# Second layer-norm statistics for the first twelve tiles moved into the tail of the first expert pass; add-back reordered inside the turn

A Trainium2 kernel in raw Bass, reviewed for correctness before it was run.

## The reference

~~~python
import numpy as np
import jax
import jax.numpy as jnp
def _softmax(x, axis=-1):
    return jax.nn.softmax(x, axis=axis)
def _gelu(x):
    return jax.nn.gelu(x, approximate=True)
def _silu(x):
    return jax.nn.silu(x)
def _sigmoid(x):
    return jax.nn.sigmoid(x)
def _layernorm(x, axis=-1, eps=1e-05):
    m = jnp.mean(x, axis=axis, keepdims=True)
    v = jnp.var(x, axis=axis, keepdims=True)
    return (x - m) / jnp.sqrt(v + eps)
def _scatter_add(tgt, idx, src, axis=0):
    return tgt.at[idx].add(src)
def _segment_sum(src, seg, n):
    return jax.ops.segment_sum(src, seg, n)
kernel_name = 'mk_macaron_d1_jaxref_r8_dc1da6'
def setup_inputs(seed: int=0):
    np.random.seed(seed)
    _w = jnp.asarray
    def _L0_attn_setup():
        import jax, jax.numpy as jnp
        import numpy as np
        HEAD_DIM = 64
        N_HEADS = 16
        BASE = 10000.0
        SCALES = (1.0, 4.0, 16.0)
        def _avg_cos_sin(T, head_dim, base, scales):
            pos = jnp.arange(T, dtype=jnp.float32)
            i = jnp.arange(head_dim // 2, dtype=jnp.float32)
            coss, sins = ([], [])
            for s in scales:
                freqs = 1.0 / (base * s) ** (2.0 * i / head_dim)
                ang = pos[:, None] * freqs[None, :]
                coss.append(jnp.cos(ang))
                sins.append(jnp.sin(ang))
            return (jnp.mean(jnp.stack(coss), 0), jnp.mean(jnp.stack(sins), 0))
        def _rope(x, cos, sin):
            xe = x[..., 0::2]
            xo = x[..., 1::2]
            re = xe * cos - xo * sin
            ro = xe * sin + xo * cos
            return jnp.stack([re, ro], axis=-1).reshape(x.shape)
        key = jax.random.key(seed)
        ks = jax.random.split(key, 5)
        B, T, D = (2, 256, 128)
        s = 1.0 / np.sqrt(D)
        return {'x': jax.random.normal(ks[0], (B, T, D), dtype=jnp.float32), 'Wq': jax.random.normal(ks[1], (D, N_HEADS * HEAD_DIM), dtype=jnp.float32) * s, 'Wk': jax.random.normal(ks[2], (D, N_HEADS * HEAD_DIM), dtype=jnp.float32) * s, 'Wv': jax.random.normal(ks[3], (D, N_HEADS * HEAD_DIM), dtype=jnp.float32) * s, 'Wo': jax.random.normal(ks[4], (N_HEADS * HEAD_DIM, D), dtype=jnp.float32) * s}
    _L0_attn_in = _L0_attn_setup()
    def _L0_ffn_setup():
        import jax, jax.numpy as jnp
        import numpy as np
        H, E, DFF = (128, 8, 512)
        key = jax.random.key(seed)
        ks = jax.random.split(key, 7)
        s = lambda *shape: 1.0 / np.sqrt(shape[-2] if len(shape) > 1 else shape[-1])
        x = jax.random.normal(ks[0], (2, 256, H), dtype=jnp.float32)
        Wr = jax.random.normal(ks[1], (H, E), dtype=jnp.float32) * (1.0 / np.sqrt(H))
        br = jnp.zeros((E,), dtype=jnp.float32)
        W1 = jax.random.normal(ks[2], (E, H, DFF), dtype=jnp.float32) * (1.0 / np.sqrt(H))
        b1 = jnp.zeros((E, DFF), dtype=jnp.float32)
        W2 = jax.random.normal(ks[3], (E, DFF, H), dtype=jnp.float32) * (1.0 / np.sqrt(DFF))
        b2 = jnp.zeros((E, H), dtype=jnp.float32)
        return {'x': x, 'Wr': Wr, 'br': br, 'W1': W1, 'b1': b1, 'W2': W2, 'b2': b2}
    _L0_ffn_in = _L0_ffn_setup()
    _d = {'L0_attn_x': _L0_attn_in['x'], 'L0_attn_Wq': _L0_attn_in['Wq'], 'L0_attn_Wk': _L0_attn_in['Wk'], 'L0_attn_Wv': _L0_attn_in['Wv'], 'L0_attn_Wo': _L0_attn_in['Wo'], 'L0_ffn_Wr': _L0_ffn_in['Wr'], 'L0_ffn_br': _L0_ffn_in['br'], 'L0_ffn_W1': _L0_ffn_in['W1'], 'L0_ffn_b1': _L0_ffn_in['b1'], 'L0_ffn_W2': _L0_ffn_in['W2'], 'L0_ffn_b2': _L0_ffn_in['b2']}
    _x0 = _d['L0_attn_x']
    _d['L0_attn_x'] = jax.random.normal(jax.random.fold_in(jax.random.key(seed), 1), (16, 256, 128), dtype=_x0.dtype)
    del _x0
    return _d
def reference(L0_attn_x, L0_attn_Wq, L0_attn_Wk, L0_attn_Wv, L0_attn_Wo, L0_ffn_Wr, L0_ffn_br, L0_ffn_W1, L0_ffn_b1, L0_ffn_W2, L0_ffn_b2):
    def _L0_attn_ref(x, Wq, Wk, Wv, Wo):
        import jax, jax.numpy as jnp
        import numpy as np
        HEAD_DIM = 64
        N_HEADS = 16
        BASE = 10000.0
        SCALES = (1.0, 4.0, 16.0)
        def _avg_cos_sin(T, head_dim, base, scales):
            pos = jnp.arange(T, dtype=jnp.float32)
            i = jnp.arange(head_dim // 2, dtype=jnp.float32)
            coss, sins = ([], [])
            for s in scales:
                freqs = 1.0 / (base * s) ** (2.0 * i / head_dim)
                ang = pos[:, None] * freqs[None, :]
                coss.append(jnp.cos(ang))
                sins.append(jnp.sin(ang))
            return (jnp.mean(jnp.stack(coss), 0), jnp.mean(jnp.stack(sins), 0))
        def _rope(x, cos, sin):
            xe = x[..., 0::2]
            xo = x[..., 1::2]
            re = xe * cos - xo * sin
            ro = xe * sin + xo * cos
            return jnp.stack([re, ro], axis=-1).reshape(x.shape)
        B, T, D = x.shape
        H, hd = (N_HEADS, HEAD_DIM)
        q = (x @ Wq).reshape(B, T, H, hd).transpose(0, 2, 1, 3)
        k = (x @ Wk).reshape(B, T, H, hd).transpose(0, 2, 1, 3)
        v = (x @ Wv).reshape(B, T, H, hd).transpose(0, 2, 1, 3)
        cos, sin = _avg_cos_sin(T, hd, BASE, SCALES)
        q = _rope(q, cos, sin)
        k = _rope(k, cos, sin)
        scale = 1.0 / np.sqrt(hd).astype(np.float32)
        attn = jax.nn.softmax(jnp.einsum('bhqd,bhkd->bhqk', q, k) * scale, axis=-1)
        out = jnp.einsum('bhqk,bhkd->bhqd', attn, v)
        out = out.transpose(0, 2, 1, 3).reshape(B, T, H * hd)
        return out @ Wo
    def _L0_ffn_ref(x, Wr, br, W1, b1, W2, b2):
        import jax, jax.numpy as jnp
        import numpy as np
        H, E, DFF = (128, 8, 512)
        B, S, Hd = x.shape
        n_exp = W1.shape[0]
        xt = x.reshape(-1, Hd)
        logits = xt @ Wr + br
        probs = jax.nn.softmax(logits, axis=-1)
        gate = jnp.max(probs, axis=-1)
        idx = jnp.argmax(probs, axis=-1)
        h1 = jnp.maximum(jnp.einsum('th,ehf->etf', xt, W1) + b1[:, None, :], 0.0)
        ye = jnp.einsum('etf,efh->eth', h1, W2) + b2[:, None, :]
        onehot = jax.nn.one_hot(idx, n_exp, dtype=xt.dtype)
        y = jnp.einsum('te,eth->th', onehot, ye) * gate[:, None]
        return y.reshape(B, S, Hd)
    x = L0_attn_x
    x = x + 0.5 * _L0_ffn_ref(_layernorm(x, axis=-1), L0_ffn_Wr, L0_ffn_br, L0_ffn_W1, L0_ffn_b1, L0_ffn_W2, L0_ffn_b2)
    x = x + _L0_attn_ref(_layernorm(x, axis=-1), L0_attn_Wq, L0_attn_Wk, L0_attn_Wv, L0_attn_Wo)
    x = x + 0.5 * _L0_ffn_ref(_layernorm(x, axis=-1), L0_ffn_Wr, L0_ffn_br, L0_ffn_W1, L0_ffn_b1, L0_ffn_W2, L0_ffn_b2)
    return x
_drawn_inputs = setup_inputs
def setup_inputs(seed=0):
    import zlib
    import numpy as np
    out = dict(_drawn_inputs(seed))
    spreads = {'L0_ffn_br': (0.0, 0.1), 'L0_ffn_b1': (0.0, 0.271), 'L0_ffn_b2': (0.0, 0.1)}
    factors = {}
    for name, (base, spread) in spreads.items():
        noise = np.random.default_rng([zlib.crc32(name.encode()), seed]).standard_normal(out[name].shape)
        drawn = base * np.exp(spread * noise) if base else spread * noise
        out[name] = jnp.asarray(drawn.astype(out[name].dtype))
    for name, factor in factors.items():
        out[name] = (out[name] * factor).astype(out[name].dtype)
    return out
~~~

## The kernel before

This version passed the check below.

Parts that the change does not touch are left out, as marked.

~~~python
from contextlib import ExitStack
import concourse.bass as bass
from concourse import mybir
F32 = mybir.dt.float32
F32R = mybir.dt.float32r
I32 = mybir.dt.int32
U32 = mybir.dt.uint32
ALU = mybir.AluOpType
ACT = mybir.ActivationFunctionType
AX = mybir.AxisListType
P = 128
BATCH, SEQ, D = 16, 256, 128
HEADS, HEAD = 16, 64
EXPERTS, DFF = 8, 512
TILES = BATCH * SEQ // P
QT = SEQ // P
PARTS = 2
PT = TILES // PARTS
NGP = PT + EXPERTS
NG = PARTS * NGP
FC = DFF // P
HALF = HEADS // 2
PAIRS = HALF // 2
EPS = 1e-5
ROW = 4
RING = 4
C_ID, C_LOW, C_ONE = 0, P, 2 * P
C_ROPE = 3 * P
C_DESC = C_ROPE + 4 * QT * HEAD
C_THR = C_DESC + EXPERTS
C_TIX = C_THR + PT
C_ALL = C_TIX + NGP
def constants():
    import numpy as np
    f = np.float32
    c = np.zeros((P, C_ALL), f)
# ... lines 37 to 59 left out
def macaron_kernel(nc, x, wq, wk, wv, wo, wr, br, w1, b1, w2, b2, consts, out):
    x_t = x.rearrange("b (n p) d -> p (b n) d", p=P)
    out_t = out.rearrange("b (n p) d -> p (b n) d", p=P)
    grouped_x = [nc.dram_tensor(f"grouped_x{k}", [NGP * P, D], F32).ap() for k in range(PARTS)]
    grouped_y = [nc.dram_tensor(f"grouped_y{k}", [NGP * P, D], F32).ap() for k in range(PARTS)]
    with ExitStack() as ctx:
        def sb(name, shape, dt=F32):
            return ctx.enter_context(nc.sbuf_tensor(name, shape, dt))
        def sem(name):
            return ctx.enter_context(nc.semaphore(name))
        bank = [ctx.enter_context(nc.psum_tensor(f"bank{n}", [P, 512], F32)) for n in range(8)]
        con = sb("con", [P, C_ALL])
        X = sb("X", [P, TILES, D])
        XN = sb("XN", [P, TILES, D])
# ... lines 74 to 85 left out
        Wo = sb("Wo", [P, HEADS // 2, D])
        stats = sb("stats", [P, TILES, 6])
        mv = sb("mv", [P, TILES, 2])
        ln = sb("ln", [P, 6, TILES])
        rstd = ln[:, 5, :]
        XNT = sb("XNT", [P, 2, ROW * P])
        R = sb("R", [P, 8, TILES * EXPERTS])
        small = sb("small", [P, 12, TILES])
        first_le = sb("first_le", [P, PARTS, NGP, EXPERTS - 1])
        expert_f = sb("expert_f", [P, NG])
        expert_of = sb("expert_of", [P, NG], I32)
        place = sb("place", [P, TILES], U32)
        half_gate = sb("half_gate", [P, TILES])
        XG = sb("XG", [P, RING, D])
        XT_hi = sb("XT_hi", [P, 2, P], F32R)
# ... lines 101 to 103 left out
        HT = shared[:, 2 * DFF:4 * DFF].rearrange("p (r c t) -> p r c t", r=2, c=FC)
        Y = sb("Y", [P, RING, D])
# ... lines 106 to 114 left out
        V = sb("V", [P, 2, QT, 512])
# ... lines 116 to 118 left out
        E = sb("E", [P, 4, QT, SEQ])
        W1_raw = (E[:, :, :, :].rearrange("p r t s -> p (r t s)"), V[:, :, :, :].rearrange("p h t s -> p (h t s)"))
        W1_HALF = EXPERTS * DFF // 2
        ET = sb("ET", [P, 2, QT * SEQ])
        OT = shared[:, :].rearrange("p (j s) -> p j s", j=HEADS // 2)
# ... lines 124 to 152 left out
        def ffn_sems(n):
# ... lines 154 to 177 left out
            s.y_stored = [sem(f"f{n}_y_stored{r}") for r in range(RING)]
            s.gathered = [sem(f"f{n}_gathered{r}") for r in range(TILES // ROW)]
            s.added = sem(f"f{n}_added")
            s.measured = sem(f"f{n}_measured")
            return s
        ffn = [ffn_sems(0), ffn_sems(1)]
        ln2_var = sem("ln2_var")
        ln2_sqrt = sem("ln2_sqrt")
        xn_set = sem("xn_set")
        xT_mm = sem("xT_mm")
# ... lines 188 to 210 left out
        LOGIT_BANK, X_BANK = 6, (0, 7)
        def ffn_load_store(sp, s):
# ... lines 213 to 220 left out
            for part in range(PARTS):
# ... lines 222 to 226 left out
                else:
                    with sp.Fori(first, first + behind // RING) as q:
                        for r in range(RING):
                            load(part, q * RING + r, r, q * RING + (r - RING + 1))
                            store(part - 1, q * RING + (r - behind), r)
                with sp.Fori(first + behind // RING, first + NGP // RING) as q:
                    for r in range(RING):
                        load(part, q * RING + r, r, q * RING + (r - RING + 1))
                        store(part, q * RING + (r - behind), r)
            for j in range(NG - behind, NG):
                store(PARTS - 1, j, j % RING)
        def ffn_tensor(pe, s, n):
# ... lines 239 to 259 left out
            def expert(r):
                return pe.snap(experts[r % RING], min_val=0, max_val=EXPERTS - 1)
            def slot(q, r, w1=True, th=True, tx=True, w2=True, ahead=True):
                j, p = q * RING + r, r % 2
                if w1:
# ... lines 265 to 301 left out
            for j in range(RING):
                slot(0, j, th=j >= 1, w2=j >= 2)
            with pe.Fori(1, NG // RING - 1) as q:
                for r in range(RING):
                    slot(q, r)
            for r in range(RING):
                slot(NG // RING - 1, r, tx=r < 2, ahead=r < RING - 1)
            slot(NG // RING, 0, w1=False, tx=False)
            slot(NG // RING, 1, w1=False, th=False, tx=False)
        def turn_rows(pe, s, g):
            pe.wait_ge(s.normed, ROW * (g + 1))
# ... lines 313 to 317 left out
        def rank(pe, s, part):
            pe.wait_ge(s.onehot, part + 1)
            cols = slice(part * PT * EXPERTS, (part + 1) * PT * EXPERTS)
            pe.matmul(bank[3][:, cols], lower, R[:, 3, cols], start=True, stop=True)
            pe.matmul(bank[4][:, cols], ones_sq, R[:, 3, cols], start=True, stop=True).then_inc(s.ranked, 1)
        def logits(pe, s, g):
            pe.wait_ge(s.turned_out, g + 1)
            for k in range(ROW):
                t = g * ROW + k
                mm = pe.matmul(bank[LOGIT_BANK][:, t * EXPERTS:(t + 1) * EXPERTS], XNT[:, g % 2, k * P:(k + 1) * P],
                               Wr[:, :], start=True, stop=True)
            mm.then_inc(s.logits, 1)
        def of_part(part):
            return slice(part * PT, (part + 1) * PT)
        def act_sqrt(act, sl, var_ready, count, sqrt_ready):
            act.wait_ge(var_ready, count)
            act.activation(ln[:, 1, sl], ln[:, 0, sl], ACT.Sqrt).then_inc(sqrt_ready, 1)
        def turned_out(act, s, g):
            act.wait_ge(s.turned, g + 1)
            if g >= 2:
                act.wait_ge(s.logits, g - 1)
            act.activation(XNT[:, g % 2, :], bank[g % 2][:, :], ACT.Copy).then_inc(s.turned_out, 1)
        def ffn_scalar(act, s, n):
            for part in range(PARTS):
                if part == 1 or n == 0:
                    act_sqrt(act, of_part(part), s.var_ready, part + 1, s.sqrt_ready)
                    for g in range(part * PT // ROW, (part + 1) * PT // ROW):
                        turned_out(act, s, g)
                if part == 0 and n == 0:
                    act.wait_ge(w1_in, 16 * 2)
                    for k in range(2):
                        act.activation(W1_hi[:, k * W1_HALF:(k + 1) * W1_HALF], W1_raw[k], ACT.Copy
                                       ).then_inc(w1_hi_set, 1)
                cols = slice(part * PT * EXPERTS, (part + 1) * PT * EXPERTS)
                act.wait_ge(s.shifted, part + 1)
                act.activation(R[:, 4, cols], R[:, 1, cols], ACT.Exp).then_inc(s.exped, 1)
            def copy_x(j, p):
                act.wait_ge(s.xt_mm, j + 1)
                if not (isinstance(j, int) and j < 2):
                    act.wait_ge(s.h_mm, j - 1)
                act.activation(XT_hi[:, p, :], bank[X_BANK[p]][:, 0:P], ACT.Copy).then_inc(s.xt_hi_out, 1)
            def slot(j, p, xt=True):
                act.wait_ge(s.h_mm, j + 1)
                if not (isinstance(j, int) and j < 2):
                    act.wait_ge(s.ht_mm, j - 1)
                act.activation(Hs[:, p, :], bank[1 + p][:, :], ACT.Copy).then_inc(s.h_out, 1)
                if xt:
                    copy_x(j + 2, p)
            copy_x(0, 0)
            copy_x(1, 1)
            slot(0, 0)
            slot(1, 1)
            with act.Fori(1, NG // 2 - 1) as q:
                for p in range(2):
                    slot(q * 2 + p, p)
            slot(NG - 2, 0, xt=False)
            slot(NG - 1, 1, xt=False)
        def norm_stats(dve, sl, s_var, s_sqrt, count):
            link(dve, dve.tensor_scalar(ln[:, 0, sl], mv[:, sl, 1], EPS, None, ALU.add))
            dve.drain().then_inc(s_var, 1)
            dve.wait_ge(s_sqrt, count)
            link(dve, dve.reciprocal(ln[:, 2, sl], ln[:, 1, sl]))
            link(dve, dve.tensor_tensor(ln[:, 3, sl], ln[:, 0, sl], ln[:, 2, sl], ALU.mult))
            link(dve, dve.tensor_tensor(ln[:, 4, sl], ln[:, 1, sl], ln[:, 3, sl], ALU.add))
            link(dve, dve.tensor_scalar(ln[:, 3, sl], ln[:, 4, sl], 0.5, None, ALU.mult))
            link(dve, dve.reciprocal(rstd[:, sl], ln[:, 3, sl]))
        def row_stats(dve, part):
            for t in range(part * PT, (part + 1) * PT):
                if t % 8 == 0:
                    dve.wait_ge(x_in[t // 8], 16)
                ins = dve.bn_stats(stats[:, t, :], X[:, t, :])
            link(dve, ins)
        def aggregate(dve, tiles):
            for t in tiles:
                ins = dve.bn_aggr(mv[:, t, :], stats[:, t, :])
            link(dve, ins)
        def normalise(dve, s, tiles):
            for t in tiles:
                dve.tensor_scalar(XN[:, t, :], X[:, t, :], mv[:, t, 0:1], rstd[:, t:t + 1],
                                  ALU.subtract, ALU.mult).then_inc(s.normed, 1)
        def split_w1(dve, n):
            dve.wait_ge(w1_in, 16 * 2 * (n + 1))
            dve.wait_ge(w1_hi_set, 2)
            for k in range(2):
                cols = slice(k * W1_HALF, (k + 1) * W1_HALF)
                dve.tensor_tensor(W1_lo[:, cols], W1_raw[k], W1_hi[:, cols].bitcast(F32), ALU.subtract
                                  ).then_inc(w1_lo_set, 1)
        def ffn_vector(dve, s, n):
            if n == 0:
                for part in range(PARTS):
                    row_stats(dve, part)
                    if part == 1:
                        route(dve, s, n, 0)
                    aggregate(dve, range(part * PT, (part + 1) * PT))
                    norm_stats(dve, of_part(part), s.var_ready, s.sqrt_ready, part + 1)
                    normalise(dve, s, range(part * PT, (part + 1) * PT))
                split_w1(dve, n)
                route(dve, s, n, 1)
            else:
                dve.wait_ge(wo_added, BATCH)
                for t in range(TILES - QT, TILES):
                    ins = dve.bn_stats(stats[:, t, :], X[:, t, :])
                link(dve, ins)
                aggregate(dve, range(TILES - QT, TILES))
                norm_stats(dve, of_part(1), s.var_ready, s.sqrt_ready, 2)
                normalise(dve, s, range(PT, TILES))
                split_w1(dve, n)
                route(dve, s, n, 1)
            multiply(dve, s, n)
        def route(dve, s, n, part):
# ... lines 428 to 440 left out
            desc = con[:, C_DESC:C_DESC + EXPERTS].unsqueeze(1).to_broadcast(full)
            sl = of_part(part)
            cols = slice(part * PT * EXPERTS, (part + 1) * PT * EXPERTS)
            lg, sh, cand, oh, ex, cnt, inc, exc = (R[:, k, cols] for k in range(8))
            mx, cm, se = (small[:, k, sl] for k in range(3))
# ... lines 446 to 474 left out
            dve.tensor_copy(place[:, sl], place_f).then_inc(s.placed, 1)
            tiles = slice(part * NGP, (part + 1) * NGP)
            le = [P, NGP, EXPERTS - 1]
            link(dve, dve.tensor_tensor(first_le[:, part, :, :], upto[:, 0:EXPERTS - 1].unsqueeze(1).to_broadcast(le),
# ... lines 479 to 484 left out
            link(dve, dve.tensor_scalar(half_gate[:, sl], gate, 0.5, None, ALU.mult))
        def add_back(dve, s, t):
            row = slice(t, t + 1) if isinstance(t, int) else bass.ds(t, 1)
            dve.scalar_tensor_tensor(out=X[:, row, :].squeeze(1), in0=XN[:, row, :].squeeze(1),
                                     scalar=half_gate[:, row], in1=X[:, row, :].squeeze(1),
                                     op0=ALU.mult, op1=ALU.add).then_inc(s.added, 1)
        def multiply(dve, s, n):
            dve.wait_ge(s.routed, PARTS)
            experts = [dve.alloc_register(f"dve_f{n}_expert{r}") for r in range(RING)]
            def load_expert(q, r):
                dve.reg_load(experts[r % RING], expert_of[0:1, bass.ds(q * RING + r, 1)])
            def expert(r):
                return dve.snap(experts[r % RING], min_val=0, max_val=EXPERTS - 1)
            def relu(q, r, ahead=True):
                j, p = q * RING + r, r % 2
                e = expert(r)
                dve.wait_ge(s.ht_mm, j + 1)
                if not (isinstance(j, int) and j < 2):
                    dve.wait_ge(s.y_mm, j - 1)
                for c in range(FC):
                    ins = dve.tensor_scalar(HT[:, p, c, :], bank[3 + p][:, c * P:(c + 1) * P],
                                            b1_col[:, bass.ds(e * FC + c, 1)], 0.0, ALU.add, ALU.max)
                ins.then_inc(s.ht_out, 1)
                if ahead:
                    load_expert(q, r + 1)
            def x_lo(j, r):
                dve.wait_ge(s.xt_hi_out, j + 1)
                if not (isinstance(j, int) and j < 2):
                    dve.wait_ge(s.h_mm, j - 1)
                dve.tensor_tensor(XT_lo[:, r % 2, :], bank[X_BANK[r % 2]][:, 0:P], XT_hi[:, r % 2, :].bitcast(F32),
                                  ALU.subtract).then_inc(s.xt_lo_out, 1)
            def add_b2(j, r, stores):
                e = expert(r)
                dve.wait_ge(s.y_mm, j + 1)
                if stores is not None:
                    dve.wait_ge(s.y_stored[r], stores * 16)
                dve.tensor_tensor(Y[:, r, :], bank[5 + r % 2][:, 0:D], b2_all[:, bass.ds(e * D, D)],
                                  ALU.add).then_inc(s.y_out, 1)
            load_expert(0, 0)
            for j in range(3):
                x_lo(j, j)
            for j in range(RING):
                relu(0, j)
                x_lo(j + 3, j + 3)
                if j >= 1:
                    add_b2(j - 1, j - 1, None)
            last = NG // RING - 1
            back = NG // RING - PT // RING
            def turn(q, groups, end=False):
                for r in range(RING):
                    relu(q, r, ahead=not (end and r == RING - 1))
                    if not end or r + 3 < RING:
                        x_lo(q * RING + (r + 3), r + 3)
                    add_b2(q * RING + (r - 1), (r - 1) % RING, q if r else q - 1)
                    if groups:
                        t = (q - back) * RING + r
                        add_back(dve, s, t)
                        if n == 0:
                            dve.wait_ge(s.added, t + 1)
                            dve.bn_stats(stats[:, bass.ds(t, 1), :].squeeze(1),
                                         X[:, bass.ds(t, 1), :].squeeze(1)).then_inc(s.measured, 1)
            for first, end, groups in ((1, back, ()), (back, back + PT // RING // 2, (0, 1)),
                                       (back + PT // RING // 2, last, (2, 3))):
                for g in groups:
                    dve.wait_ge(s.gathered[g], 16 * ROW)
                with dve.Fori(first, end) as q:
                    turn(q, groups)
            turn(last, True, end=True)
            add_b2(NG - 1, RING - 1, NG // RING - 1)
        def ffn_gpsimd(pool, s, n):
            for part in range(PARTS):
                pool.wait_ge(s.placed, part + 1)
                if n == 0 and part == 0:
                    pool.wait_ge(zero_fill, 16 * PARTS)
                for t in range(part * PT, (part + 1) * PT):
                    pool.indirect_dma_start(out=grouped_x[part], out_offset=bass.IndirectOffsetOnAxis(ap=place[:, t:t + 1], axis=0),
                                            in_=XN[:, t, :], in_offset=None).then_inc(s.scattered[part], 16)
            if n == 0:
                pool.wait_ge(attn_w_in, 16 * 7)
                pool.tensor_copy(w_hi[:, :, :], w_raw[:, :, :]).then_inc(w_hi_set, 1)
                pool.wait_ge(w_hi_set, 1)
                pool.tensor_tensor(w_lo[:, :, :], w_raw[:, :, :], w_hi[:, :, :].bitcast(F32),
                                   ALU.subtract).then_inc(w_lo_set, 1)
            results_stored(pool, s, 0)
            for t in range(PT):
                gather(pool, s, t)
            if n == 1:
                results_stored(pool, s, 1)
                for t in range(PT, TILES):
                    gather(pool, s, t)
        def results_stored(pool, s, part):
            for r in range(RING):
                pool.wait_ge(s.y_stored[r], 16 * (part + 1) * (NGP // RING))
            pool.wait_ge(s.scattered[part], 16 * PT)
        def gather(pool, s, t):
            pool.indirect_dma_start(out=XN[:, t, :], out_offset=None, in_=grouped_y[t // PT],
                                    in_offset=bass.IndirectOffsetOnAxis(ap=place[:, t:t + 1], axis=0)
                                    ).then_inc(s.gathered[t // ROW], 16)
        WO_BANK, LAST_WO_BANK, TX_BANK = 6, 7, 0
        ACT_PROBS = (0, 8, 10)
        REST_AT = 1 + PT // 4
        V_AT = ((4, 5), (6, 7))
        PROB_LAG, TURN_LAG, PV_LAG = 2, 3, 4
        def behind(b, h, lag):
            return (b - 1, h - lag + HEADS) if h < lag else (b, h - lag)
        def pe_turn_x(pe, b, first=False):
            pe.wait_ge(xn_set, b + 1)
            if not first:
                pe.wait_ge(v_set, 4 * b - 1)
            for t in range(QT):
                mm = pe.transpose(bank[TX_BANK][:, t * P:(t + 1) * P], xn[:, t, :], ident)
            mm.then_inc(xT_mm, 1)
        def pe_project(pe, tau, half, m):
            kind, t = m // QT, m % QT
            bk = m % 2
# ... lines 600 to 704 left out
        def attention_tensor(pe):
# ... lines 706 to 711 left out
            pe_batch(pe, 0, first=True)
            with pe.Fori(1, BATCH - 1) as b:
                pe_batch(pe, b)
            pe_batch(pe, BATCH - 1, last=True)
# ... lines 716 to 738 left out
        def act_et(act, b, h, first=False):
            act.wait_ge(et_mm, HEADS * b + h + 1)
            if not first:
                act.wait_ge(pv_mm, HEADS * b + h - 1)
            act.activation(ET[:, h % 2, :], bank[4 + h % 2][:, :], ACT.Copy).then_inc(et_set, 1)
        def act_exp(act, b, h, first=False):
            act.wait_ge(max_set, HEADS * b + h + 1)
            if not first:
                act.wait_ge(et_mm, HEADS * b + h - 3)
            for t in range(QT):
                ins = act.activation(E[:, h % 4, t, :], bank[2 + h % 2][:, t * SEQ:(t + 1) * SEQ], ACT.Exp,
                                     bias=negmax[:, h % 2, t:t + 1], accum_out=total[:, h % 2, t:t + 1])
            ins.then_inc(exp_set, 1)
        def act_prob(act, b, h):
            act.wait_ge(recip_set, HEADS * b + h + 1)
            for t in range(QT):
                ins = act.activation(E[:, h % 4, t, :], E[:, h % 4, t, :], ACT.Copy, scale=recip[:, h % 2, t:t + 1])
            ins.then_inc(prob_act_set, 1)
        def act_batch(act, b, first=False, last=False):
            for half in range(2):
                prep = not (last and half == 1)
                tau = 2 * b + half + 1
                tgt = 1 - half
                for i in range(HALF):
                    h = HALF * half + i
                    if last and half == 1 and i > HALF - PT // ROW:
                        turned_out(act, ffn[1], i - (HALF - PT // ROW) - 1)
                    if i == 0 or i == 3:
                        act_hi(act, 2 * b + half, half, 2 if i == 0 else 3)
                    if prep and i >= 6:
                        act_hi(act, tau, tgt, i - 6)
                    if h % 2 == 0 and not (first and h < PV_LAG + 2):
                        eb, eh = behind(b, h, PV_LAG + 2)
                        act_ot(act, eb, eh // 2, first=first)
                    if not (first and h < 1):
                        act_exp(act, *behind(b, h, 1), first=first and h < 5)
                    if not (first and h < TURN_LAG):
                        act_et(act, *behind(b, h, TURN_LAG), first=first and h - TURN_LAG < 2)
                    if (h - PROB_LAG) % HEADS in ACT_PROBS and not (first and h < PROB_LAG):
                        act_prob(act, *behind(b, h, PROB_LAG))
                    if prep and i in V_AT[half]:
                        act_v(act, tau, tgt, V_AT[half].index(i))
                    if half == 0 and i == 6 and not last:
                        act_x_hi(act, b + 1)
                    if last and half == 1 and i == 1:
                        act_sqrt(act, of_part(0), ffn[1].var_ready, 1, ffn[1].sqrt_ready)
        def attention_scalar(act):
            act_sqrt(act, of_part(0), ln2_var, 1, ln2_sqrt)
            act_x_hi(act, 0)
            for t in range(QT):
                act_v(act, 0, 0, t)
            for j in range(PAIRS - 2):
                act_hi(act, 0, 0, j)
            act_batch(act, 0, first=True)
            with act.Fori(1, REST_AT) as b:
                act_batch(act, b)
            act_sqrt(act, of_part(1), ln2_var, 2, ln2_sqrt)
            act.activation(ln[:, 4, 0:1], ones[:, 0:1], ACT.Exp)
            with act.Fori(REST_AT, BATCH - 1) as b:
                act_batch(act, b)
            act_batch(act, BATCH - 1, last=True)
            for h in range(HEADS, HEADS + PV_LAG + 1):
                if h == HEADS:
                    turned_out(act, ffn[1], PT // ROW - 1)
                    act_exp(act, BATCH - 1, HEADS - 1)
                if h % 2 == 0:
                    act_ot(act, BATCH - 1, (h - PV_LAG - 2) // 2)
                if h - TURN_LAG < HEADS:
                    act_et(act, BATCH - 1, h - TURN_LAG)
        def dve_xn(dve, b, first=False):
            if not first:
                dve.wait_ge(xT_mm, b)
            for t in range(QT):
                tile = b * QT + t
                ins = dve.tensor_scalar(xn[:, t, :], X[:, bass.ds(tile, 1), :].squeeze(1) if not isinstance(b, int) else X[:, tile, :],
                                        mv[:, bass.ds(tile, 1), 0:1].squeeze(1), rstd[:, bass.ds(tile, 1)],
                                        ALU.subtract, ALU.mult)
            ins.then_inc(xn_set, 1)
        def dve_x_lo(dve, b):
            dve.wait_ge(xT_hi_set, b + 1)
            dve.tensor_tensor(xT_lo[:, :], bank[TX_BANK][:, 0:SEQ], xT_hi[:, :].bitcast(F32),
                              ALU.subtract).then_inc(xT_lo_set, 1)
        def dve_rope(dve, n, half, m, first=False):
            kind, t = m // QT, m % QT
            dve.wait_ge(proj_mm, 6 * n + m + 1)
            if not (first and m < 2):
                dve.wait_ge(rot_set, 4 * n + m - 1)
            src = bank[m % 2][:, :]
            pb = m % 2
            dve.tensor_tensor(rot_u[:, pb, :].rearrange("p (h d) -> p h d", d=HEAD),
                              src.rearrange("p (h d) -> p h d", d=HEAD),
                              table(kind, 0, t).unsqueeze(1).to_broadcast([P, HALF, HEAD]), ALU.mult)
            dve.tensor_tensor(rot_w[:, pb, :].rearrange("p (h j d) -> p h j d", j=2, h=HALF)[:, :, ::-1, :],
                              src.rearrange("p (h j d) -> p h j d", j=2, h=HALF),
                              table(kind, 1, t).rearrange("p (j d) -> p j d", j=2).unsqueeze(1)
                              .to_broadcast([P, HALF, 2, HEAD // 2]), ALU.mult).then_inc(rope_w, 1)
        def dve_lo(dve, n, half, j):
            dve.wait_ge(qk_hi_set, 4 * n + j + 1)
            dve.tensor_tensor(qk_lo[:, half, j, :, :], bank[6][:, :].rearrange("p (k s) -> p k s", k=2),
                              qk_hi[:, half, j, :, :].bitcast(F32), ALU.subtract).then_inc(qk_lo_set, 1)
        def dve_max(dve, b, h):
            dve.wait_ge(score_mm, HEADS * b + h + 1)
            dve.tensor_reduce(negmax[:, h % 2, :], bank[2 + h % 2][:, :].rearrange("p (t s) -> p t s", t=QT),
                              AX.X, ALU.max, negate=True).then_inc(max_set, 1)
# ... lines 843 to 855 left out
                              ALU.add).then_inc(wo_added, 1)
        def dve_measure(dve, b):
            dve.wait_ge(wo_added, b + 1)
            for t in range(QT):
                row = bass.ds(b * QT + t, 1)
                dve.bn_stats(stats[:, row, :].squeeze(1), X[:, row, :].squeeze(1)).then_inc(ffn[1].measured, 1)
        def dve_batch(dve, b, first=False, last=False, rest=False):
            for half in range(2):
                prep = not (last and half == 1)
                tau = 2 * b + half + 1
                tgt = 1 - half
                for i in range(HALF):
                    h = HALF * half + i
                    if i == 0 or (i == 4 and half == 0):
                        dve_lo(dve, 2 * b + half, half, 2 if i == 0 else 3)
                    if prep and i >= 6:
                        dve_lo(dve, tau, tgt, i - 6)
                    if not (first and h < PROB_LAG):
                        dve_prob(dve, *behind(b, h, PROB_LAG))
                    if i == 4 and half == 1:
                        dve_lo(dve, 2 * b + half, half, 3)
                    dve_max(dve, b, h)
                    if half == 0 and i == 5 and not first:
                        dve_wo(dve, b - 1)
                    if half == 0 and i == 4 and not last:
                        dve_xn(dve, b + 1)
                    if prep and i < 4:
                        dve_rope(dve, tau, tgt, i)
                    if half == 0 and i == 6 and not last:
                        dve_x_lo(dve, b + 1)
                    if half == 0 and i == 7 and not first:
                        dve_measure(dve, b - 1)
                    if last and half == 1 and i == 1:
                        dve.wait_ge(ffn[1].measured, PT)
                        aggregate(dve, range(PT))
                        norm_stats(dve, of_part(0), ffn[1].var_ready, ffn[1].sqrt_ready, 1)
                    if last and half == 1 and i == 2:
                        dve.wait_ge(turn_mm, 4 * 2 * BATCH)
                    if last and half == 1 and 2 <= i < 2 + PT // ROW:
                        normalise(dve, ffn[1], range((i - 2) * ROW, (i - 1) * ROW))
                    if half == 1 and i >= 4 and rest:
                        t = PT + (b - 1) * 4 + (i - 4)
                        add_back(dve, ffn[0], t)
                        dve.wait_ge(ffn[0].added, t + 1)
                        dve.bn_stats(stats[:, bass.ds(t, 1), :].squeeze(1),
                                     X[:, bass.ds(t, 1), :].squeeze(1)).then_inc(ffn[0].measured, 1)
        def attention_vector(dve):
            dve.wait_ge(ffn[0].measured, PT)
            aggregate(dve, range(PT))
            norm_stats(dve, of_part(0), ln2_var, ln2_sqrt, 1)
            dve_xn(dve, 0, first=True)
            dve_x_lo(dve, 0)
            for m in range(4):
                dve_rope(dve, 0, 0, m, first=True)
            for j in range(PAIRS - 2):
                dve_lo(dve, 0, 0, j)
            dve_batch(dve, 0, first=True)
            for g in range(PT // ROW, TILES // ROW):
                dve.wait_ge(ffn[0].gathered[g], 16 * ROW)
            with dve.Fori(1, REST_AT) as b:
                dve_batch(dve, b, rest=True)
            dve.wait_ge(ffn[0].measured, TILES)
            aggregate(dve, range(PT, TILES))
            norm_stats(dve, of_part(1), ln2_var, ln2_sqrt, 2)
            with dve.Fori(REST_AT, BATCH - 1) as b:
                dve_batch(dve, b)
            dve_batch(dve, BATCH - 1, last=True)
            for h in range(HEADS - PROB_LAG, HEADS):
                dve_prob(dve, BATCH - 1, h)
            dve.wait_ge(ffn[1].measured, TILES - QT)
            route(dve, ffn[1], 1, 0)
            aggregate(dve, range(PT, TILES - QT))
            dve_wo(dve, BATCH - 1, last=True)
            dve.wait_ge(wo_added, BATCH)
        def pool_rot(pool, n, m):
            pool.wait_ge(rope_w, 4 * n + m + 1)
            if m == 0 and not (isinstance(n, int) and n == 0):
                pool.wait_ge(turn_mm, 4 * n)
            pool.tensor_tensor(rot[:, m // QT, m % QT, :], rot_u[:, m % 2, :], rot_w[:, m % 2, :],
                               ALU.add).then_inc(rot_set, 1)
        def attention_gpsimd(pool):
            pool.wait_ge(ffn[0].added, PT)
            for m in range(4):
                pool_rot(pool, 0, m)
            results_stored(pool, ffn[0], 1)
            for n in range(1, 3):
                for m in range(4):
                    pool_rot(pool, n, m)
                for t in range(PT + (n - 1) * PT // 2, PT + n * PT // 2):
                    gather(pool, ffn[0], t)
            with pool.Fori(3, 2 * BATCH) as n:
                for m in range(4):
                    pool_rot(pool, n, m)
        def load_w1(sp):
            for k in range(2):
                sp.dma_start(W1_raw[k].rearrange("p (e f) -> p e f", e=EXPERTS // 2),
                             w1[k * EXPERTS // 2:(k + 1) * EXPERTS // 2].rearrange("e p f -> p e f")).then_inc(w1_in, 16)
        @block.sync
        def _(sp):
            sp.dma_start(con[:, :], consts).then_inc(con_in, 16)
            for g in range(4):
                sp.dma_start(X[:, 8 * g:8 * g + 8, :], x_t[:, 8 * g:8 * g + 8, :]).then_inc(x_in[g], 16)
            sp.dma_start(Wr[:, :], wr).then_inc(small_in, 16)
            sp.dma_start(br_all[:, :], br.rearrange("(a e) -> a e", a=1).to_broadcast([P, EXPERTS])).then_inc(small_in, 16)
            sp.dma_start(b1_rows[:, :], b1.rearrange("e (c p) -> (e c) p", p=P)).then_inc(small_in, 16)
            sp.dma_start(b2_all[:, :], b2.rearrange("(a e) d -> a (e d)", a=1).to_broadcast([P, EXPERTS * D])
                         ).then_inc(small_in, 16)
            sp.wait_ge(const_set, 1)
            for k in range(PARTS):
                sp.dma_start(grouped_x[k].rearrange("(n p) d -> p n d", p=P),
                             zero[:, :].unsqueeze(1).to_broadcast([P, NGP, D])).then_inc(zero_fill, 16)
# ... lines 967 to 976 left out
            ffn_load_store(sp, ffn[1])
            for g in range(TILES // ROW):
                sp.wait_ge(ffn[1].added, ROW * (g + 1))
                sp.dma_start(out_t[:, ROW * g:ROW * g + ROW, :], X[:, ROW * g:ROW * g + ROW, :]).then_inc(out_done, 16)
            sp.wait_ge(out_done, 16 * (TILES // ROW))
        @block.tensor
        def _(pe):
# ... lines 984 to 993 left out
        def _(dve):
# ... lines 995 to 998 left out
            ffn_vector(dve, ffn[1], 1)
            for t in range(PT, TILES):
                if t % ROW == 0:
                    dve.wait_ge(ffn[1].gathered[t // ROW], 16 * ROW)
                add_back(dve, ffn[1], t)
        @block.gpsimd
        def _(pool):
# ... lines 1006 to 1010 left out
def kernel(L0_attn_x, L0_attn_Wq, L0_attn_Wk, L0_attn_Wv, L0_attn_Wo, L0_ffn_Wr, L0_ffn_br, L0_ffn_W1, L0_ffn_b1,
           L0_ffn_W2, L0_ffn_b2):
    import numpy as np
    import concourse.bacc as bacc
    from concourse.bass_utils import run_bass_kernel_spmd
    arrays = {
# ... lines 1017 to 1023 left out
    args = [nc.dram_tensor(name, a.shape, mybir.dt.from_np(a.dtype), kind="ExternalInput").ap()
            for name, a in arrays.items()]
    out = nc.dram_tensor("out_0", (BATCH, SEQ, D), F32, kind="ExternalOutput").ap()
# ... lines 1027 to 1030 left out
~~~

## The change

The change takes the layer-norm aggregation off the start of attention. Tiles 0 to 11 are aggregated while the first feed-forward pass still has its last four slots to run, with the ACT square root slipped between two slots. Tiles 12 to 15 join the later aggregation of tiles 16 to 31. Inside each turn the residual add now comes before the `b2` add, so one instruction separates it from the `bn_stats` that waits on it.

~~~diff
--- before.py
+++ after.py
@@ -366,11 +366,15 @@
             copy_x(0, 0)
             copy_x(1, 1)
             slot(0, 0)
             slot(1, 1)
-            with act.Fori(1, NG // 2 - 1) as q:
+            with act.Fori(1, NG // 2 - 2) as q:
                 for p in range(2):
                     slot(q * 2 + p, p)
+            slot(NG - 4, 0)
+            if n == 0:
+                act_sqrt(act, slice(0, PT - RING), ln2_var, 1, ln2_sqrt)
+            slot(NG - 3, 1)
             slot(NG - 2, 0, xt=False)
             slot(NG - 1, 1, xt=False)
         def norm_stats(dve, sl, s_var, s_sqrt, count):
             link(dve, dve.tensor_scalar(ln[:, 0, sl], mv[:, sl, 1], EPS, None, ALU.add))
@@ -534,12 +538,13 @@
                 for r in range(RING):
                     relu(q, r, ahead=not (end and r == RING - 1))
                     if not end or r + 3 < RING:
                         x_lo(q * RING + (r + 3), r + 3)
+                    t = (q - back) * RING + r
+                    if groups:
+                        add_back(dve, s, t)
                     add_b2(q * RING + (r - 1), (r - 1) % RING, q if r else q - 1)
                     if groups:
-                        t = (q - back) * RING + r
-                        add_back(dve, s, t)
                         if n == 0:
                             dve.wait_ge(s.added, t + 1)
                             dve.bn_stats(stats[:, bass.ds(t, 1), :].squeeze(1),
                                          X[:, bass.ds(t, 1), :].squeeze(1)).then_inc(s.measured, 1)
@@ -548,8 +553,12 @@
                 for g in groups:
                     dve.wait_ge(s.gathered[g], 16 * ROW)
                 with dve.Fori(first, end) as q:
                     turn(q, groups)
+            if n == 0:
+                dve.wait_ge(s.measured, PT - RING)
+                aggregate(dve, range(PT - RING))
+                norm_stats(dve, slice(0, PT - RING), ln2_var, ln2_sqrt, 1)
             turn(last, True, end=True)
             add_b2(NG - 1, RING - 1, NG // RING - 1)
         def ffn_gpsimd(pool, s, n):
             for part in range(PARTS):
@@ -782,18 +791,17 @@
                         act_x_hi(act, b + 1)
                     if last and half == 1 and i == 1:
                         act_sqrt(act, of_part(0), ffn[1].var_ready, 1, ffn[1].sqrt_ready)
         def attention_scalar(act):
-            act_sqrt(act, of_part(0), ln2_var, 1, ln2_sqrt)
             act_x_hi(act, 0)
             for t in range(QT):
                 act_v(act, 0, 0, t)
             for j in range(PAIRS - 2):
                 act_hi(act, 0, 0, j)
             act_batch(act, 0, first=True)
             with act.Fori(1, REST_AT) as b:
                 act_batch(act, b)
-            act_sqrt(act, of_part(1), ln2_var, 2, ln2_sqrt)
+            act_sqrt(act, slice(PT - RING, TILES), ln2_var, 2, ln2_sqrt)
             act.activation(ln[:, 4, 0:1], ones[:, 0:1], ACT.Exp)
             with act.Fori(REST_AT, BATCH - 1) as b:
                 act_batch(act, b)
             act_batch(act, BATCH - 1, last=True)
@@ -899,11 +907,8 @@
                         dve.wait_ge(ffn[0].added, t + 1)
                         dve.bn_stats(stats[:, bass.ds(t, 1), :].squeeze(1),
                                      X[:, bass.ds(t, 1), :].squeeze(1)).then_inc(ffn[0].measured, 1)
         def attention_vector(dve):
-            dve.wait_ge(ffn[0].measured, PT)
-            aggregate(dve, range(PT))
-            norm_stats(dve, of_part(0), ln2_var, ln2_sqrt, 1)
             dve_xn(dve, 0, first=True)
             dve_x_lo(dve, 0)
             for m in range(4):
                 dve_rope(dve, 0, 0, m, first=True)
@@ -914,10 +919,10 @@
                 dve.wait_ge(ffn[0].gathered[g], 16 * ROW)
             with dve.Fori(1, REST_AT) as b:
                 dve_batch(dve, b, rest=True)
             dve.wait_ge(ffn[0].measured, TILES)
-            aggregate(dve, range(PT, TILES))
-            norm_stats(dve, of_part(1), ln2_var, ln2_sqrt, 2)
+            aggregate(dve, range(PT - RING, TILES))
+            norm_stats(dve, slice(PT - RING, TILES), ln2_var, ln2_sqrt, 2)
             with dve.Fori(REST_AT, BATCH - 1) as b:
                 dve_batch(dve, b)
             dve_batch(dve, BATCH - 1, last=True)
             for h in range(HEADS - PROB_LAG, HEADS):
~~~

## The check

The check is the build for the chip, then a run in the instruction-level simulator with its race detector on. The run must end, and the outputs must be finite and agree with the reference within bounds. The ways it can end:

A. it passes
B. a data race: two accesses to the same memory (SBUF, PSUM or DRAM) that nothing orders, a PSUM bank conflict among them
C. a semaphore race: a wait that different increments can meet, or an increment or clear that is not ordered with a wait and can change what the wait sees
D. deadlock or hang: instructions wait on each other for ever, whether the build finds the cycle, the simulator stops, or the run times out
E. NaN or inf turns up in an output or on the way
F. wrong values: finite, but they differ from the reference by more than the check allows
G. a read of memory that was never written or still holds another tile's data, or an access out of bounds
H. the build refuses the kernel: no space, an operand or instruction that the hardware rules do not allow, or a check of the builder such as low-precision accumulation
I. the chip stops the program with an error

## The review, before the run

Numbers used: PT=16, RING=4, NG=48, `back`=8, `last`=11, REST_AT=5.

**Deadlock at the new handshake (least trusted place).** DVE stops after turn 10 in `norm_stats(dve, slice(0, PT - RING), ln2_var, ln2_sqrt, 1)` until ACT runs its sqrt. ACT stops after `slot(NG - 4, 0)` (slot 44) until DVE increments `ln2_var`.
- Turn 10 ends with `relu` 43, `x_lo` 46 and `add_b2` 42.
- `x_lo(46)` waits `xt_hi_out` >= 47. That is `copy_x(46)`, issued by ACT slot 44, which precedes the sqrt. One slot earlier would have deadlocked.
- `relu(43)` needs `ht_mm` >= 44 and `add_b2(42)` needs `y_mm` >= 43. From the PE prologue and epilogue flags, slot j does h(j), turn(j-1), x(j+2) and y(j-2), so both lie in PE slot 44.
- PE slot 44 needs `Hs` of 43 (ACT slot 43), `x_lo(44)` and `relu(42)`. None of these needs ACT slot 45.
- ACT slot 44 needs `h_mm` >= 45, `ht_mm` >= 43 and `xt_mm` >= 47, all reached by the end of PE slot 44.
- The Y-ring waits need only earlier stores. The cycle does not close.

**Slot coverage on ACT.** `Fori(1, NG // 2 - 2)` runs q = 1 to 21, slots 2 to 43. Slots 44 to 47 follow explicitly, and `xt=False` still starts at 46. For n = 1 the sqrt is skipped.

**Measured counts.** Turns 8, 9 and 10 cover tiles 0 to 11, giving 12 increments against `wait_ge(s.measured, PT - RING)`. Turn 11 adds 4 and attention batches 1 to 4 add 16, giving 32 against `wait_ge(ffn[0].measured, TILES)`.

**Which tiles attention needs early.** `dve_xn(b + 1)` up to b = 4 reads batch 5, tiles 10 and 11. Tile 12 is first read in batch 5, after the second `norm_stats`. Twelve tiles is exactly enough.

**Stats reuse.** `dve_measure` in batches 1 to 4 overwrites stats of tiles 0 to 7, already aggregated. Tiles 12 to 15 keep theirs until `aggregate(dve, range(PT - RING, TILES))`. Their next overwrite is in batch 7.

**Ordering lost with the old handshake.** DVE no longer waits for ACT before `dve_xn(dve, 0, first=True)`. Its final `add_b2` waits `y_mm` >= 48, which depends on `ht_out`, `ht_mm` and `h_out` of slot 47, ACT's last work. ACT no longer waits for DVE directly. `act_x_hi(act, 0)` should wait on the PE transpose, which waits `xn_set`, and DVE raises that after `multiply`. Both orders survive transitively.

**ln rows.** ACT reads row 0 and writes row 1 between `ln2_var` and `ln2_sqrt`, with counts 1 then 2. DVE cannot reach the second increment before the first sqrt. The Exp warm-up writes `ln[:, 4, 0:1]` after `ln2_var` >= 2, so DVE's use of columns 0 to 11 is over. The second pass touches only columns 12 to 31.

**add_back moved.** X and XN are disjoint from what `add_b2` touches. Gathers for groups 0 to 3 are waited on before their loops. `wait_ge(s.added, t + 1)` still precedes `bn_stats`. Pool's `wait_ge(ffn[0].added, PT)` can now pass before `add_b2(46)`, but `pool_rot` also waits `rope_w`, which DVE raises after `multiply`.

**Builder.** `t = (q - back) * RING + r` is now formed in the first loop too, where q - 8 is negative. It is used only under `if groups:`, so it should stay an unused expression. A range check at construction is the one build risk.

**Numerics.** The variance, sqrt and Newton step are unchanged. Sqrt sits among Copy activations, and the Trainium skill's "ScalarE: Activation LUTs" page says cheap functions such as copy appear in every table set.

Chances: A 87, B 3, C 1, D 4, E 0.5, F 1.5, G 0.5, H 2, I 0.5.

Forecast: A

## The result

The version passed the check.

## An earlier try

An earlier version of this change deadlocked:

~~~text
DeadlockException: Deadlock detected!
simulate(): machine quiescent with 6 timeline(s) still parked — deadlock:
  core 0 I-1350: parked on SemWait { wait: SyncWait { sync_type: semaphore, id: 141, ant_name: Some("f0_h_out"), wait_mode: sem_ge_imm, wait_value: Some(45), wait_reg: None }, receive_overhead_ns: 12 }
  core 0 I-3787: parked on SemWait { wait: SyncWait { sync_type: semaphore, id: 201, ant_name: Some("ln2_var"), wait_mode: sem_ge_imm, wait_value: Some(1), wait_reg: None }, receive_overhead_ns: 8 }
  core 0 I-3789: parked on DeviceAcquire { device: Engine { engine: Activation, component: WAIT_STAGE }, role: OTHER, parts: DeviceParts { mask: 65535, mode: 0 } }
  core 0 I-388: parked on SemWait { wait: SyncWait { sync_type: semaphore, id: 145, ant_name: Some("f0_y_out"), wait_mode: sem_ge_imm, wait_value: Some(43), wait_reg: None }, receive_overhead_ns: 0 }
  core 0 I-5970: parked on SemWait { wait: SyncWait { sync_type: semaphore, id: 138, ant_name: Some("f0_xt_hi_out"), wait_mode: sem_ge_imm, wait_value: Some(47), wait_reg: None }, receive_overhead_ns: 11 }
[cut]
~~~

From that version to this one:

~~~diff
--- before.py
+++ after.py
@@ -364,21 +364,21 @@
                 if xt:
                     copy_x(j + 2, p)
             copy_x(0, 0)
             copy_x(1, 1)
             slot(0, 0)
             slot(1, 1)
             with act.Fori(1, NG // 2 - 2) as q:
                 for p in range(2):
                     slot(q * 2 + p, p)
+            slot(NG - 4, 0)
             if n == 0:
                 act_sqrt(act, slice(0, PT - RING), ln2_var, 1, ln2_sqrt)
-            slot(NG - 4, 0)
             slot(NG - 3, 1)
             slot(NG - 2, 0, xt=False)
             slot(NG - 1, 1, xt=False)
         def norm_stats(dve, sl, s_var, s_sqrt, count):
             link(dve, dve.tensor_scalar(ln[:, 0, sl], mv[:, sl, 1], EPS, None, ALU.add))
             dve.drain().then_inc(s_var, 1)
             dve.wait_ge(s_sqrt, count)
             link(dve, dve.reciprocal(ln[:, 2, sl], ln[:, 1, sl]))
             link(dve, dve.tensor_tensor(ln[:, 3, sl], ln[:, 0, sl], ln[:, 2, sl], ALU.mult))
~~~

## Which parts matter

Each of these was run through the same check:

- the change without its part at lines 370 to 373 (from `with act.Fori(1, NG // 2 - 1) as q:`) of the kernel before: deadlocked ("DeadlockException: Deadlock detected! / simulate(): machine quiescent with 10 timeline(s) still parked — deadlock: /   core 0 I-1415: parked on SemWait { wait: SyncWait { sync_type: semaphore, id: 143, ant_name: Some("f0_ht_out"), wait_mode: sem_ge_imm, wait_value: Some(45), wait_reg: None }, receive_overhead_ns: 12 }")
- the change without its part at lines 552 to 552 (from `turn(last, True, end=True)`) of the kernel before: deadlocked ("DeadlockException: Deadlock detected! / simulate(): machine quiescent with 6 timeline(s) still parked — deadlock: /   core 0 I-1407: parked on SemWait { wait: SyncWait { sync_type: semaphore, id: 141, ant_name: Some("f0_h_out"), wait_mode: sem_ge_imm, wait_value: Some(46), wait_reg: None }, receive_overhead_ns: 12 }")
- the change without its part at lines 903 to 919 (from `dve.wait_ge(ffn[0].measured, PT)`) of the kernel before: failed with a data race ("RaceCondition: Single-core race (core 0) / WRITE(ln) without proper synchronization with prior op READ(ln) which is Activation instruction #484, but this WRITE is only synchronized with Activation instructions through #479. / Prior Instruction I-4227 : ACT Activation wait:S[ln2_var]>=2 out=[dt.float32@ln_set+44:[[192, 128], [1, 20]]] in=[dt.float32@ln_set+12:[[192, 128], [1, 20]], 0, 1, 0] func=ActivationFunctionType.Sqrt  update:S[ln2_sqrt]++1")

## Why

The new code makes DVE and ACT wait on each other in the middle of a running pipeline. It holds because ACT's wait stands after everything DVE needs from ACT to reach its own half.

**Where ACT stops.**
- ACT order is now: the loop through slot 43, `slot(NG - 4, 0)` which is slot 44, the sqrt waiting `ln2_var >= 1`, then `slot(NG - 3, 1)`. Slot j ends with `copy_x(j + 2, p)`, so slot 44 raises `xt_hi_out` to 47.
- DVE order in the last trip of turn 10 is: `relu` 43, `x_lo(46)` waiting `xt_hi_out >= 47`, `add_back`, `add_b2` 42. After the loop comes `norm_stats`, which raises `ln2_var`.
- ACT's producer for `x_lo(46)` stands before ACT's wait, so that wait closes no cycle. That the waits through PE close none either rests on the inferred PE order and on the pass.

The earlier try differs only in having the sqrt before slot 44. ACT then parked on `ln2_var >= 1`, and DVE could not pass `x_lo(46)`, which stands before `norm_stats`. The trace shows both: `ln2_var` at 1 and `f0_xt_hi_out` at 47. The parked `f0_h_out` at 45 (raised by ACT slot 44) and `f0_y_out` at 43 (raised by `add_b2` 42, after `x_lo(46)`) are the same stop seen elsewhere.

**Both halves must move together.**
- Without the ACT part, the first sqrt is gone from both places, since `attention_scalar` no longer has it. DVE's `dve.wait_ge(s_sqrt, count)` is never met, and turn 11 never starts. The run shows `f0_ht_out` waited at 45, which is `relu(44)`, the first of turn 11.
- Without the DVE part, nothing raises `ln2_var` before turn 11. ACT stops after slot 44, and the run shows `f0_h_out` waited at 46, which ACT slot 45 raises.

**The counts on `ln2_var`.** DVE raises it once in `multiply` and once after the `rest` batches. ACT waits for 1 on columns 0 to 11 and for 2 on columns 12 to 31.

With the old `attention_vector` kept, DVE raises it three times. The second rise comes at the start of attention, and its wait for `ln2_sqrt` 1 is already met. ACT's second sqrt needs only 2, so it may read row 0 of columns 12 to 31 while DVE's third `norm_stats` rewrites row 0 of 16 to 31. The reported READ is `dt.float32@ln_set+12`, 20 wide, with `wait:S[ln2_var]>=2`. The writing instruction is not printed; in the code shown, only the first line of `norm_stats` writes that row.

**The split at twelve.** Turns 8, 9 and 10 measure tiles 0 to 11, which meets `dve.wait_ge(s.measured, PT - RING)` exactly. Up to `b = 4`, `dve_xn(b + 1)` reads at most tiles 10 and 11. Tiles 12 and 13 are read at `b = 5`, after the second `norm_stats`. Waiting for 16 there would need turn 11, which comes later. A shorter slice would leave old `rstd` for attention. Neither was run.

**Reuse of `stats`.** `dve_measure` rewrites tiles 0 to 7 in batches 1 to 4, after their aggregation. Tiles 12 to 15 are rewritten only after the second aggregation.

**The moved `add_back`.** It shares no buffer with `add_b2`, and `dve.wait_ge(s.added, t + 1)` still precedes `bn_stats`.

**Not settled.** No run leaves out the `add_back` move or the `attention_scalar` edits alone. No run shows how much later than slot 44 the sqrt could stand. The PE slot body is left out, so its order is inferred from call flags and from the waits in the traces. No timing is shown.

## On a chip

The pass shows order and values, not whether the move saves time. DVE now stops before turn 11 until ACT's sqrt is done, and the Trainium skill's "ScalarE: Activation LUTs" page puts a switch to another table set at about 2.66 µs. Whether that wait is hidden on a chip rests on nothing shown.

## The review in hindsight

The review forecast A, and the version passed. The deciding step was placing `copy_x(46)` in ACT slot 44, before the sqrt, and `x_lo(46)` in turn 10, before `norm_stats`. Its remark that "One slot earlier would have deadlocked" is what the earlier try did, on the same wait of 47.

Its line that DVE cannot reach the second `ln2_var` increment before the first sqrt follows from the code, since the first `norm_stats` waits for `ln2_sqrt` before DVE goes on. The run with the old `attention_vector` kept adds a third increment, and the result is a race on `ln`.

The claim that none of the waits it listed needs ACT slot 45 rested on PE call flags rather than on the PE body, and the pass supports it. The review did not ask how far past slot 44 the sqrt might go. The negative `t` in the first loop, its named build risk, did no harm.

## What to carry to other kernels

When a two-way handshake is put inside a running software pipeline, list each engine's code order and find everything each side consumes before its half, directly or through a third engine. The other side must produce its share of that before its own wait, and run-ahead such as `copy_x(j + 2)` can move that point by whole slots. Move both halves together, and recount every increment of the shared semaphore. One extra increment left behind can let a later wait pass early; here it was reported as a data race.
